# Feed-forward phase: down projection and second layernorm rescheduled to later slots of each group

A Trainium2 kernel in raw Bass, reviewed for correctness before it was run.

## The reference

~~~python
import numpy as np
import jax
import jax.numpy as jnp
def _softmax(x, axis=-1):
    return jax.nn.softmax(x, axis=axis)
def _gelu(x):
    return jax.nn.gelu(x, approximate=True)
def _silu(x):
    return jax.nn.silu(x)
def _sigmoid(x):
    return jax.nn.sigmoid(x)
def _layernorm(x, axis=-1, eps=1e-05):
    m = jnp.mean(x, axis=axis, keepdims=True)
    v = jnp.var(x, axis=axis, keepdims=True)
    return (x - m) / jnp.sqrt(v + eps)
def _scatter_add(tgt, idx, src, axis=0):
    return tgt.at[idx].add(src)
def _segment_sum(src, seg, n):
    return jax.ops.segment_sum(src, seg, n)
kernel_name = 'mk_seq_postln_d1_jaxref_r8_5413f3'
def setup_inputs(seed: int=0):
    np.random.seed(seed)
    _w = jnp.asarray
    def _L0_attn_setup():
        import jax, jax.numpy as jnp
        import numpy as np
        DIM = 256
        HEADS = 16
        DIM_HEAD = 128
        INNER = HEADS * DIM_HEAD
        def rotate_half(x):
            x1, x2 = jnp.split(x, 2, axis=-1)
            return jnp.concatenate((-x2, x1), axis=-1)
        def rotary_pos(n, dim_head, dtype):
            inv_freq = 1.0 / 10000.0 ** (jnp.arange(0, dim_head, 2, dtype=jnp.float32) / dim_head)
            seq = jnp.arange(n, dtype=jnp.float32)
            freqs = jnp.einsum('i,j->ij', seq, inv_freq)
            return jnp.concatenate((freqs, freqs), axis=-1).astype(dtype)
        def apply_rotary(pos, t):
            return t * jnp.cos(pos) + rotate_half(t) * jnp.sin(pos)
        key = jax.random.key(seed)
        ks = jax.random.split(key, 9)
        s = 0.02
        return {'x': jax.random.normal(ks[0], (2, 256, DIM), dtype=jnp.float32), 'Wq': jax.random.normal(ks[1], (DIM, INNER), dtype=jnp.float32) * s, 'bq': jnp.zeros((INNER,), dtype=jnp.float32), 'Wk': jax.random.normal(ks[2], (DIM, INNER), dtype=jnp.float32) * s, 'bk': jnp.zeros((INNER,), dtype=jnp.float32), 'Wv': jax.random.normal(ks[3], (DIM, INNER), dtype=jnp.float32) * s, 'bv': jnp.zeros((INNER,), dtype=jnp.float32), 'Wo': jax.random.normal(ks[4], (INNER, DIM), dtype=jnp.float32) * s, 'bo': jnp.zeros((DIM,), dtype=jnp.float32)}
    _L0_attn_in = _L0_attn_setup()
    def _L0_ffn_setup():
        import jax, jax.numpy as jnp
        import numpy as np
        HIDDEN = 256
        INTER = 1024
        B, S = (4, 128)
        def _qmatmul(x, w_int8, scale):
            y = jnp.einsum('bsh,ho->bso', x, w_int8.astype(x.dtype))
            return y * scale
        key = jax.random.key(seed)
        ks = jax.random.split(key, 7)
        x = jax.random.normal(ks[0], (B, S, HIDDEN), dtype=jnp.float32)
        w_gate = jax.random.randint(ks[1], (HIDDEN, INTER), -128, 128, dtype=jnp.int32).astype(jnp.int8)
        w_up = jax.random.randint(ks[2], (HIDDEN, INTER), -128, 128, dtype=jnp.int32).astype(jnp.int8)
        w_down = jax.random.randint(ks[3], (INTER, HIDDEN), -128, 128, dtype=jnp.int32).astype(jnp.int8)
        s_gate = jax.random.uniform(ks[4], (INTER,), dtype=jnp.float32) * 0.02 + 0.001
        s_up = jax.random.uniform(ks[5], (INTER,), dtype=jnp.float32) * 0.02 + 0.001
        s_down = jax.random.uniform(ks[6], (HIDDEN,), dtype=jnp.float32) * 0.02 + 0.001
        return {'x': x, 'w_gate': w_gate, 'w_up': w_up, 'w_down': w_down, 's_gate': s_gate, 's_up': s_up, 's_down': s_down}
    _L0_ffn_in = _L0_ffn_setup()
    _d = {'L0_attn_x': _L0_attn_in['x'], 'L0_attn_Wq': _L0_attn_in['Wq'], 'L0_attn_bq': _L0_attn_in['bq'], 'L0_attn_Wk': _L0_attn_in['Wk'], 'L0_attn_bk': _L0_attn_in['bk'], 'L0_attn_Wv': _L0_attn_in['Wv'], 'L0_attn_bv': _L0_attn_in['bv'], 'L0_attn_Wo': _L0_attn_in['Wo'], 'L0_attn_bo': _L0_attn_in['bo'], 'L0_ffn_w_gate': _L0_ffn_in['w_gate'], 'L0_ffn_w_up': _L0_ffn_in['w_up'], 'L0_ffn_w_down': _L0_ffn_in['w_down'], 'L0_ffn_s_gate': _L0_ffn_in['s_gate'], 'L0_ffn_s_up': _L0_ffn_in['s_up'], 'L0_ffn_s_down': _L0_ffn_in['s_down']}
    _x0 = _d['L0_attn_x']
    _d['L0_attn_x'] = jax.random.normal(jax.random.fold_in(jax.random.key(seed), 1), (4, 1024, 256), dtype=_x0.dtype)
    del _x0
    return _d
def reference(L0_attn_x, L0_attn_Wq, L0_attn_bq, L0_attn_Wk, L0_attn_bk, L0_attn_Wv, L0_attn_bv, L0_attn_Wo, L0_attn_bo, L0_ffn_w_gate, L0_ffn_w_up, L0_ffn_w_down, L0_ffn_s_gate, L0_ffn_s_up, L0_ffn_s_down):
    def _L0_attn_ref(x, Wq, bq, Wk, bk, Wv, bv, Wo, bo):
        import jax, jax.numpy as jnp
        import numpy as np
        DIM = 256
        HEADS = 16
        DIM_HEAD = 128
        INNER = HEADS * DIM_HEAD
        def rotate_half(x):
            x1, x2 = jnp.split(x, 2, axis=-1)
            return jnp.concatenate((-x2, x1), axis=-1)
        def rotary_pos(n, dim_head, dtype):
            inv_freq = 1.0 / 10000.0 ** (jnp.arange(0, dim_head, 2, dtype=jnp.float32) / dim_head)
            seq = jnp.arange(n, dtype=jnp.float32)
            freqs = jnp.einsum('i,j->ij', seq, inv_freq)
            return jnp.concatenate((freqs, freqs), axis=-1).astype(dtype)
        def apply_rotary(pos, t):
            return t * jnp.cos(pos) + rotate_half(t) * jnp.sin(pos)
        b, n, _ = x.shape
        scale = DIM_HEAD ** (-0.5)
        def proj(W, bias):
            t = x @ W + bias
            return t.reshape(b, n, HEADS, DIM_HEAD).transpose(0, 2, 1, 3)
        q = proj(Wq, bq) * scale
        k = proj(Wk, bk)
        v = proj(Wv, bv)
        pos = rotary_pos(n, DIM_HEAD, x.dtype)
        q = apply_rotary(pos, q)
        k = apply_rotary(pos, k)
        sim = jnp.einsum('bhid,bhjd->bhij', q, k)
        causal = jnp.triu(jnp.ones((n, n), dtype=bool), k=1)
        sim = jnp.where(causal, -jnp.finfo(sim.dtype).max, sim)
        attn = jax.nn.softmax(sim, axis=-1)
        out = jnp.einsum('bhij,bhjd->bhid', attn, v)
        out = out.transpose(0, 2, 1, 3).reshape(b, n, INNER)
        return out @ Wo + bo
    def _L0_ffn_ref(x, w_gate, w_up, w_down, s_gate, s_up, s_down):
        import jax, jax.numpy as jnp
        import numpy as np
        HIDDEN = 256
        INTER = 1024
        B, S = (4, 128)
        def _qmatmul(x, w_int8, scale):
            y = jnp.einsum('bsh,ho->bso', x, w_int8.astype(x.dtype))
            return y * scale
        gate = jax.nn.silu(_qmatmul(x, w_gate, s_gate))
        up = _qmatmul(x, w_up, s_up)
        fuse = gate * up
        return _qmatmul(fuse, w_down, s_down)
    x = L0_attn_x
    x = _layernorm(x + _L0_attn_ref(x, L0_attn_Wq, L0_attn_bq, L0_attn_Wk, L0_attn_bk, L0_attn_Wv, L0_attn_bv, L0_attn_Wo, L0_attn_bo), axis=-1)
    x = _layernorm(x + _L0_ffn_ref(x, L0_ffn_w_gate, L0_ffn_w_up, L0_ffn_w_down, L0_ffn_s_gate, L0_ffn_s_up, L0_ffn_s_down), axis=-1)
    return x
_drawn_inputs = setup_inputs
def setup_inputs(seed=0):
    import zlib
    import numpy as np
    out = dict(_drawn_inputs(seed))
    spreads = {'L0_attn_bq': (0.0, 0.8),
     'L0_attn_bk': (0.0, 0.8),
     'L0_attn_bv': (0.0, 0.1),
     'L0_attn_bo': (0.0, 0.1)}
    factors = {'L0_attn_Wq': 8.0, 'L0_attn_Wk': 8.0}
    for name, (base, spread) in spreads.items():
        noise = np.random.default_rng([zlib.crc32(name.encode()), seed]).standard_normal(out[name].shape)
        drawn = base * np.exp(spread * noise) if base else spread * noise
        out[name] = jnp.asarray(drawn.astype(out[name].dtype))
    for name, factor in factors.items():
        out[name] = (out[name] * factor).astype(out[name].dtype)
    return out
~~~

## The kernel before

This version passed the check below.

Parts that the change does not touch are left out, as marked.

~~~python
import numpy as np
import concourse.bass as bass
from concourse import mybir
F32, F32R, BF16, I8 = mybir.dt.float32, mybir.dt.float32r, mybir.dt.bfloat16, mybir.dt.int8
F16 = mybir.dt.float16
ACT, ALU, AX = mybir.ActivationFunctionType, mybir.AluOpType, mybir.AxisListType
B, N, DIM = 4, 1024, 256
H, D = 16, 128
P = 128
KT = DIM // P
NT = N // P
GQ = 512
TPG = GQ // P
HEADS = B * H
PAIRS = HEADS // 2
INTER = 1024
JT = INTER // P
FG = B * N // GQ
SCALE = D ** -0.5
EPS = 1e-5
MASKED = -1e33
WQKV = 3 * KT * P
UP = 2.0 ** 15
DOWN = 2.0 ** -16
X1_UP = 2.0 ** 11
def layer(nc, x_rows, x_cols, w_heads, bias_qk, bias_v, wo_heads, bias_o, wg8, wu8, wd8, s_gate, s_up,
          s_down, rope_cos, rope_sin, ident_in, mask_in, out):
    def sb(name, shape, dt=F32):
        return nc.alloc_sbuf_tensor(name, shape, dt)
    def pb(name, cols):
        return nc.alloc_psum_tensor(name, [P, cols], F32)
    def sem(name):
        return nc.alloc_semaphore(name)
    attn_d = nc.dram_tensor("attn_d", (B, P, NT, DIM), F32).ap()
    w_d = nc.dram_tensor("w_d", (H, P, 4 * KT * P), F16).ap()
    wv_d = nc.dram_tensor("wv_d", (H // 2, P, 4 * KT * P), F16).ap()
    wo_d = nc.dram_tensor("wo_d", (H // 2, P, 4 * DIM), F16).ap()
# ... lines 38 to 40 left out
    AT_X, AT_W, AT_WV, AT_QK, AT_OT, AT_END = 0, 16384, 24576, 28672, 61440, 77824
# ... lines 42 to 46 left out
    W = [at(AT_W + 4096 * i, f"W{t}", [P, 2, 2, KT, P]) for i, t in enumerate("AB")]
    WV = [at(AT_WV + 2048 * i, f"WV{t}", [P, 2, KT, 2, P]) for i, t in enumerate("AB")]
    QK = [at(AT_QK + 16384 * i, f"QK{t}", [P, 2, 2, N]) for i, t in enumerate("AB")]
    OT = [at(AT_OT + 8192 * i, f"OT{t}", [P, 2, N]) for i, t in enumerate("AB")]
    V = [sb(f"V{s}", [P, 2, NT, 2 * P], F16) for s in "AB"]
    WO = [sb(f"WO{s}", [P, 2, 2, DIM], F16) for s in "AB"]
# ... lines 53 to 58 left out
    PT = [sb(f"PT{g}", [P, TPG * (g + 1), 2, TPG, P], F16) for g in range(2)]
# ... lines 60 to 88 left out
    sum_down = sb("sum_down", [P, NT])
    s_prod = sb("s_prod", [P, JT])
    s_max = sb("s_max", [P, 1])
    f_down, f_up = sb("f_down", [P, 1]), sb("f_up", [P, 1])
# ... lines 93 to 99 left out
    w8, w32 = (x_raw[:, :, :].rearrange("p t n -> p (t n)")[:, 0:3 * KT * INTER // 4].bitcast(t)
               .rearrange("p (w n) -> p w n", w=3) for t in (I8, mybir.dt.int32))
    sg_t = sb("sg_t", [P, 2, JT])
    bo_b = sb("bo_b", [P, DIM])
    sd_b = x_raw[:, 1, N - DIM:]
# ... lines 105 to 110 left out
    S = [pb(f"S{i}", N) for i in range(3)]
    O = pb("O", GQ)
    X = pb("X", GQ)
# ... lines 114 to 231 left out
    def wait(e, s, value):
        if not (isinstance(value, int) and value <= 0):
            e.wait_ge(s, value)
    def n_has(n, project):
        return project and not (isinstance(n, int) and n + 2 >= HEADS)
    def output_of(n, par, s, out_proj):
        if not out_proj:
            return None
        slots = {3: 2, 5: 3} if par else {5: 0, 7: 1}
        return (n - par, slots[s]) if s in slots else None
    POOL_V0, POOL_V1 = {4: 1, 5: 2}, {7: 0}
    ATTEND = {0: [(0, 0), (0, 1), (0, 2), (0, 3)], 3: [(1, 0)], 4: [(1, 1), (1, 2), (1, 3)], 5: [(1, 4)],
              6: [(1, 5), (1, 6), (1, 7)]}
    def sequence_timelines(e, run):
        def four(first, next_x=None):
            run(first, 0, 0, True, True, True, True)
            run(first + 1, 1, 0, True, True, True, True)
            run(first + 2, 0, 1, True, True, True, True, next_x)
            run(first + 3, 1, 1, True, True, True, True, next_x)
        run(-1, 1, 1, False, False, True, False)
        run(0, 0, 0, True, False, True, False)
        run(1, 1, 0, True, True, True, False)
        run(2, 0, 1, True, True, True, True)
        run(3, 1, 1, True, True, True, True)
        for it in range(1, H // 4 - 1):
            four(it * 4)
        for b in range(0, B - 1):
            four(b * H + (H - 4), b + 1)
            for it in range(1, H // 4):
                four(b * H + it * 4 + (H - 4))
        run(HEADS - 4, 0, 0, True, True, True, True)
        run(HEADS - 3, 1, 0, True, True, True, True)
        run(HEADS - 2, 0, 1, True, True, True, True)
        run(HEADS - 1, 1, 1, True, True, False, True)
        run(HEADS, 0, 0, False, True, False, True)
    fuse = [at(AT_QK + 16384 * (i // 4) + 2048 * (i % 4), f"fuse{i}", [P, 2, GQ]) for i in range(8)]
    ffn_w = [at(AT_QK + o, f"ffn_w{i}", [P, KT * INTER])[:, :] for i, o in enumerate((8192, 12288, 24576))]
    x1T = [[at(AT_OT + o + 2048 * i, f"x1T{o}{i}", [P, KT, GQ]) for i in range(2)] for o in (4096, 12288)]
    def fuse_of(g, j):
        return fuse[(JT * g + j) % len(fuse)]
    fuse_f = [rot[:, 0, :], rot[:, 1, :], cos_t[:, 0:GQ], cos_t[:, GQ:]]
    silu = [swap[:, i, :] for i in range(4)]
    down_s = rot[:, 2:4, :].rearrange("p b (t c) -> p b t c", c=DIM)
    down_psum = [S[2][:, i * GQ:(i + 1) * GQ].rearrange("p (t c) -> p t c", c=DIM) for i in range(2)]
    w8_in, rows_in, w_ready, wd_ready, half_in = (
        sem(n) for n in ("w8_in", "rows_in", "w_ready", "wd_ready", "half_in"))
    s_abs, s_summed, s_scaled = (sem(n) for n in ("s_abs", "s_summed", "s_scaled"))
    summed, measured, averaged, eps_in, powed, shifted = (
        [sem(f"{n}{w}") for w in (1, 2)] for n in ("summed", "measured", "averaged", "eps_in", "powed", "shifted"))
    x1_done, y_done, out_done = (sem(n) for n in ("x1_done", "y_done", "out_done"))
    normalised = (x1_done, y_done)
    xt_up, xt_hi, xt_lo, gate_up, silued, fused, fuse_hi, fuse_lo, downed, down_read = (
        sem(n) for n in ("xt_up", "xt_hi", "xt_lo", "gate_up", "silued", "fused", "fuse_hi", "fuse_lo", "downed",
                         "down_read"))
    DOWN_AFTER = {0: [-2], 1: [-1], 2: [], 3: [0, 1], 4: [2], 5: [3], 6: [4], 7: [5]}
    DOWN_AFTER_FIRST = {5: [0], 6: [1], 7: [2]}
    TURN_AT = 4
    def gate_up_psum(g, j):
        two = [S[0][:, 0:GQ], S[0][:, GQ:]], [S[1][:, 0:GQ], S[1][:, GQ:]], [O[:, :], X[:, :]]
        return two[j % 2 if g == 0 else (j if j <= TURN_AT else j + 1) % 3]
    def last_in_banks(g, j):
        if g == 0:
            return j - 1
        return 8 * g + {0: -2, 1: -1, 2: 0}.get(j, 0) + (1 if g == 1 and j < 2 else 0) if j < 3 else \
            8 * g + {3: 1, 4: 2, 5: 4, 6: 5, 7: 3}[j]
    def turned(g, t):
        return (X if g == 0 else (O, X)[t])[:, :]
    late_rows = [x.rearrange("p (t c) -> p t c", c=DIM) for x in (
        flat(planes[:, :, :], "an").bitcast(F32), p_row[:, 0, :])]
    def rows(g, t, count=1):
        if g < 2:
            held = resid[:, g * TPG + t:g * TPG + t + count, :]
        elif g < 5:
            held = late_rows[0][:, (g - 2) * TPG + t:(g - 2) * TPG + t + count, :]
        elif g == 5:
            held = late_rows[1][:, t:t + count, :]
        else:
            held = resid[:, (g - 4) * TPG + t:(g - 4) * TPG + t + count, :]
        return held.rearrange("p a c -> p (a c)")
    def groups(run):
        for g in range(1, FG):
            for j in range(JT):
                run(g, g % 2, False, g < FG - 1, j)
    with nc.Block() as block:
        @block.sync
        def _(sp):
            sp.dma_start(bqk[:, :, :], bias_qk).then_inc(bias_in, 16)
            for half, loaded in ((0, x_first), (1, x_in)):
                sp.dma_start(halves(x_raw, None, half), x_cols[0][:, :, half * GQ:(half + 1) * GQ].rearrange(
                    "t p n -> p t n")).then_inc(loaded, 16)
            for dst, src in ((cos_t[:, :], rope_cos), (sin_t[:, :], rope_sin),
                             (rot[:, 0, 0:P], mask_in), (bv_t[:, :], bias_v), (sg_t[:, 0, :], s_gate),
                             (sg_t[:, 1, :], s_up), (bo_b[:, :], bias_o.to_broadcast([P, DIM]))):
                sp.dma_start(dst, src).then_inc(consts_in, 16)
            def run(n, par, vb, own, prev, project, out_proj, next_x=None):
                for s in range(8):
                    if s == 0 and prev:
                        turn(n - 1, 7)
                    if s > 0 and own:
# ... lines 331 to 390 left out
        def _(pool):
            def run(n, par, vb, own, prev, project, out_proj, next_x=None):
                m = n + 1
                for s in range(8):
# ... lines 395 to 436 left out
                    if n % H == H - 3 and n < HEADS - H and s >= 6:
                        b, half = n // H + 1, s - 6
                        pool.wait_ge(x_scaled, 2 * b + 2)
                        nc.gpsimd.tensor_scalar(halves(x_raw, None, half), halves(x_raw, None, half),
                                                sx[:, b % 2:b % 2 + 1], None, ALU.mult).then_inc(x_up, 1)
                    if next_x is not None and par == 0 and s in (3, 7):
                        half = s // 4
                        pool.wait_ge(x_hi, n_x(next_x, half))
# ... lines 445 to 467 left out
            def v_halves(pair, i):
                whole, tiles = v_sb[:, i, :].rearrange("p (t c) -> p t c", t=2), slice(2 * i, 2 * i + 2)
                k = 3 * (pair - H // 2) + i + 1
                pool.wait_ge(v_hi, 4 * pair + i + 1)
                pool.wait_ge(attended, n_att(2 * pair - 3, 1, 7))
                nc.gpsimd.tensor_copy(V[pair % 2][:, 0, tiles, :], whole).then_inc(vp_hi, 1)
                pool.wait_ge(vp_hi, k)
                nc.gpsimd.tensor_tensor(V[pair % 2][:, 1, tiles, :], whole, V[pair % 2][:, 0, tiles, :],
                                        ALU.subtract).then_inc(vp_lo, 1)
            def ffn_weights(piece):
                i, cols = piece // 2, slice((piece % 2) * INTER, (piece % 2 + 1) * INTER)
                if piece == 0:
                    pool.wait_ge(w8_in, 48)
                    pool.wait_ge(w_lo, n_w(H - 1, 1))
                    pool.wait_ge(wv_lo, H // 2)
                    pool.wait_ge(folded, H // 2)
                nc.gpsimd.tensor_copy(ffn_w[i][:, cols], w8[:, i, cols]).then_inc((w_ready, w_ready, wd_ready)[i], 1)
            def w_scale(m):
                pool.wait_ge(wq_scaled, 5 * m + 2)
                raw = w_raw[m % 2][:, :, :, :].rearrange("p q t c -> p (q t c)")
                nc.gpsimd.tensor_scalar(raw, raw, sw[:, m:m + 1], None, ALU.mult).then_inc(w_up, 1)
            def w_low(m, q):
                pool.wait_ge(w_hi, n_w(m, q))
                nc.gpsimd.tensor_tensor(W[m % 2][:, q, 1, :, :], w_raw[m % 2][:, q, :, :],
                                        W[m % 2][:, q, 0, :, :], ALU.subtract).then_inc(w_lo, 1)
            pool.wait_ge(consts_in, 16 * 7)
            for table in (cos_t, sin_t):
                nc.gpsimd.tensor_scalar(table[:, :], table[:, :], DOWN, None, ALU.mult).then_inc(tables, 1)
            pool.wait_ge(tables, 2)
            pool.wait_ge(w_lo, 2)
            pool.wait_ge(x_lo, 2)
            nc.gpsimd.memset(minus_half[:, :], -0.5).then_inc(half_in, 1)
            pool.wait_ge(half_in, 1)
            def inverse_root(w, g):
                pool.wait_ge(eps_in[w], g + 1)
                wait(pool, normalised[w], TPG * g)
                nc.gpsimd.tensor_tensor(rstd[:, w, :], var_eps[:, w, :], minus_half[:, :], ALU.pow
                                        ).then_inc(powed[w], 1)
            def group(g, par, first, more, j):
                pool.wait_ge(fuse_hi, 8 * g + (j + 1))
                nc.gpsimd.tensor_tensor(fuse_of(g, j)[:, 1, :], fuse_f[j % 4],
                                        fuse_of(g, j)[:, 0, :], ALU.subtract).then_inc(fuse_lo, 1)
                if more and j == 1:
                    inverse_root(0, g + 1)
                if not first and j == 4:
                    inverse_root(1, g - 1)
            sequence_timelines(pool, run)
            groups(group)
            pool.wait_ge(y_done, TPG * (FG - 1))
            for half in range(2):
                two = slice(2 * half, 2 * half + 2)
                pool.wait_ge(eps_in[1], FG + half)
                nc.gpsimd.tensor_tensor(rstd[:, 1, two], var_eps[:, 1, two], minus_half[:, two], ALU.pow
                                        ).then_inc(powed[1], 1)
        @block.scalar
        def _(act):
            copy = lambda o, i: nc.scalar.activation(o, i, ACT.Copy)
            def x_high(b, half):
                if b == 0:
                    act.wait_ge(x_scaled, 2)
                    nc.scalar.activation(halves(xT, 0, half), halves(x_raw, None, half), ACT.Copy,
                                         scale=sx[:, 0:1]).then_inc(x_hi, 1)
                else:
                    act.wait_ge(x_up, 2 * (b - 1) + half + 1)
                    copy(halves(xT, 0, half), halves(x_raw, None, half)).then_inc(x_hi, 1)
            def w_high(m, q):
                into, raw = (a.rearrange("p t c -> p (t c)") for a in (W[m % 2][:, q, 0], w_raw[m % 2][:, q]))
                if m == 0:
                    act.wait_ge(wq_scaled, 2)
                    nc.scalar.activation(into, raw, ACT.Copy, scale=sw[:, 0:1]).then_inc(w_hi, 1)
                else:
                    act.wait_ge(w_up, m)
                    if m > 1:
                        act.wait_ge(w_kept[m % 2], n_two(m - 2))
                    copy(into, raw).then_inc(w_hi, 1)
            def load_w(m):
                wait(act, w_lo, n_w(m - 2, 1) if m > 1 else 0)
                act.dma_start(w_raw[m % 2][:, :, :, :], qk_part(w_heads[m])).then_inc(W_in[m % 2], 16)
            def load_w_halves(m):
                act.wait_ge(chunked, n_four(m - 2, 3))
                for i in range(2):
                    act.wait_ge(w_kept[i], n_two(H - 2 + i))
                act.dma_start(W[m % 2][:, :, :, :, :].rearrange("p q a t c -> p (q a t c)"), w_d[m % H]
                              ).then_inc(w_loaded[m % 2], 16)
            def wv_high(pair):
                if pair == 0:
                    act.wait_ge(scaled, 3)
                    nc.scalar.activation(by_head(0, 0), wv_raw[0][:, :, :, :], ACT.Copy, scale=sv[:, 0:1]).then_inc(wv_hi, 1)
                else:
# ... lines 557 to 590 left out
            def run(n, par, vb, own, prev, project, out_proj, next_x=None):
                m, nxt = n + 1, 1 - par
                for s in range(8):
# ... lines 594 to 609 left out
                    if s < 4 and project:
                        chunk_out(n, m, s)
                    if next_x is not None and par == 0 and s in (2, 5):
                        act.wait_ge(chunked, n_four(m, s // 4 * 2 + 1))
                        x_high(next_x, s // 4)
# ... lines 615 to 651 left out
                    if par == 1 and s == 6 and n > H:
                        load_wo_halves(n // 2)
                    if next_x is not None and s % 2 == 0 and par == 0:
                        two = slice(s, s + 2)
                        act.wait_ge(added, n_added(n - (H - 2), 3))
                        act.dma_start(attn_d[(next_x + 2) % B][:, two, :], half_resid(next_x)[:, two, :]
                                      ).then_inc(attn_out, 16)
                    if next_x is not None and s % 2 == 1 and par == 1:
                        two = slice(s - 1, s + 1)
                        act.wait_ge(attn_out, next_x * 64)
# ... lines 662 to 708 left out
                act.wait_ge(maxed, n_scored(n, s))
                nc.scalar.activation(row_psum(n, s)[:, 0:cols], p_row[:, k % 2, 0:cols], ACT.Exp,
                                     bias=neg_max[:, s:s + 1], scale=-1.0,
                                     accum_out=row_sum[:, s:s + 1]).then_inc(exped, 1)
            def probs_high(n, s):
                k, cols = n_row(n, s), (s + 1) * P
                act.wait_ge(recip_ok, k + 1)
                wait(act, turned_in[k % 3], 16 * (k // 3))
                nc.scalar.activation(row_halves(n, s)[:, 0], row_psum(n, s)[:, 0:cols].rearrange(
                    "p (j q) -> p j q", q=P), ACT.Copy, scale=recip[:, s:s + 1]).then_inc(high, 1)
            def chunk_out(n, m, c):
                act.wait_ge(chunked, n_four(m, c))
                if c == 0:
                    if m < H:
                        act.wait_ge(wq_scaled, 5 * m + 4)
                    else:
                        act.wait_ge(batched, n_batched(m, 5))
                wait(act, rot_done, n_four(m - 1, c))
                for lo, hi in ((0, D // 2), (D // 2, 0)):
                    nc.scalar.activation(swap[lo:lo + D // 2, c, :], row_psum(n, c)[hi:hi + D // 2, GQ:], ACT.Identity,
                                         bias=bqx[hi:hi + D // 2, m // H % 2, c % 2, m % H:m % H + 1]).then_inc(chunk_sb, 1)
            def fuse_high(g, j):
                act.wait_ge(fused, 8 * g + (j + 1))
                wait(act, downed, 8 * g + (j + 1) - len(fuse))
                copy(fuse_of(g, j)[:, 0, :], fuse_f[j % 4]).then_inc(fuse_hi, 1)
            def normalise(w, g):
                act.wait_ge(shifted[w], g + 1)
                for t in range(TPG):
                    normal(w, g, t)
            def normal(w, g, t):
                nc.scalar.activation(rows(g, t), rows(g, t), ACT.Identity, bias=shift[:, w, t:t + 1],
                                     scale=rstd[:, w, t:t + 1]).then_inc(normalised[w], 1)
            def x1T_high(g, par, t):
                act.wait_ge(xt_up, KT * g + (t + 1))
                nc.scalar.activation(x1T[par][0][:, t, :], turned(g, t), ACT.Copy, scale=X1_UP).then_inc(xt_hi, 1)
            def group(g, par, first, more, j):
                act.wait_ge(gate_up, 16 * g + (2 * j + 1))
                if first and j == 0:
                    act.wait_ge(s_scaled, 5)
                wait(act, fused, 8 * g + (j - 3))
                nc.scalar.activation(silu[j % 4], gate_up_psum(g, j)[0], ACT.Silu,
                                     scale=sg_t[:, 0, j:j + 1]).then_inc(silued, 1)
                if more and j == 3:
                    normalise(0, g + 1)
                if not first and j == 6:
                    normalise(1, g - 1)
                if j > 0:
                    fuse_high(g, j - 1)
                elif g > 0:
                    fuse_high(g - 1, JT - 1)
                if more and j == TURN_AT + 1 and not first:
                    for t in range(KT):
                        x1T_high(g + 1, 1 - par, t)
            sequence_timelines(act, run)
            for t in range(KT):
                x1T_high(1, 1, t)
            groups(group)
            fuse_high(FG - 1, JT - 1)
        @block.vector
        def _(dve):
            sub = lambda o, a, b: nc.vector.tensor_tensor(o, a, b, ALU.subtract)
            ts, stt = nc.vector.tensor_scalar, nc.vector.scalar_tensor_tensor
            def weigh_w(m):
                dve.wait_ge(W_in[m % 2], n_two(m))
                wait(dve, wq_summed, m - 1)
                nc.vector.tensor_reduce(wq_max[:, m % 2:m % 2 + 1], w_raw[m % 2][:, :, :, :].rearrange("p q t c -> p (q t c)"),
                                        AX.X, ALU.max, apply_absolute_value=True).then_inc(wq_abs, 1)
            def take_w(m):
                dve.wait_ge(wq_summed, m + 1)
                ts(gw[:, m:m + 1], w_sum(m), 1e-9, 1.0 / UP, ALU.max, ALU.mult).then_inc(wq_scaled, 1)
            def scale_w(m):
                one = slice(m, m + 1)
                dve.wait_ge(wq_scaled, 5 * m + 1)
                nc.vector.reciprocal(sw[:, one], gw[:, one]).then_inc(wq_scaled, 1)
                dve.wait_ge(x_scaled, 2)
                ts(one_x[:, :], gw[:, one], gx[:, 0:1], None, ALU.mult).then_inc(wq_scaled, 1)
                dve.wait_ge(wq_scaled, 5 * m + 2)
                ts(bqx[:, 0, :, m], bqk[:, :, m], sx[:, 0:1], sw[:, one], ALU.mult, ALU.mult).then_inc(wq_scaled, 1)
                dve.wait_ge(wq_scaled, 5 * m + 3)
                stt(to_score[:, 0, one], one_x[:, :], -SCALE / DOWN ** 2, one_x[:, :], ALU.mult, ALU.mult
                    ).then_inc(wq_scaled, 1)
            def weigh_v(pair):
                dve.wait_ge(WV_in[pair % 2], n_two(pair))
                nc.vector.tensor_reduce(wv_max[:, :, pair], wv_raw[pair % 2][:, :, :, :].rearrange("p h t c -> p t h c"), AX.XY,
                                        ALU.max, apply_absolute_value=True).then_inc(w_abs, 1)
                dve.wait_ge(w_abs, pair + 1)
                dve.wait_ge(xmaxed, 3)
                wait(dve, bounded, pair - 1)
                nc.vector.tensor_tensor(bprod[:, pair % 2, :], wv_max[:, :, pair], xmax[:, 0, :], ALU.mult
# ... lines 798 to 1104 left out
                    dve.wait_ge(measured[w], TPG * g + (t + 1))
                    wait(dve, shifted[w], g)
                    dve.nop(nofuse=True)
                    nc.vector.bn_aggr(mv[:, w, t, :], stats[:, w, t, :]).then_inc(averaged[w], 1)
                dve.wait_ge(averaged[w], TPG * g + TPG)
                wait(dve, powed[w], g)
                nc.vector.tensor_scalar(var_eps[:, w, :], mv[:, w, :, 1], EPS, None, ALU.add).then_inc(eps_in[w], 1)
            def shifts(w, g):
                dve.wait_ge(powed[w], g + 1)
                wait(dve, normalised[w], TPG * g)
                stt(shift[:, w, :], mv[:, w, :, 0], -1.0, rstd[:, w, :], ALU.mult, ALU.mult).then_inc(shifted[w], 1)
            def first_sums(g):
                if g == 2:
                    dve.wait_ge(late_in, 48)
                if g == FG - 2:
                    dve.wait_ge(added, n_added(HEADS, 3))
                for pair in range(2):
                    first_sum(g, pair)
            def first_sum(g, pair):
                two = rows(g, 2 * pair, 2)
                dve.wait_ge(bo_added, H // 2)
                nc.vector.tensor_tensor(two.rearrange("p (a c) -> p a c", a=2), two.rearrange(
                    "p (a c) -> p a c", a=2), by_two(bo_b[:, :]), ALU.add).then_inc(summed[0], 1)
            def down_scaled(g):
                for pair in range(2):
                    dve.wait_ge(downed, 8 * g + JT)
                    dve.wait_ge(summed[1], 2 * g)
                    dve.wait_ge(s_scaled, 3)
                    nc.vector.tensor_tensor(down_s[:, pair, :, :], down_psum[pair], by_two(sd_b),
                                            ALU.mult).then_inc(down_read, 1)
            def second_sum(g, pair):
                two = rows(g, 2 * pair, 2)
                dve.wait_ge(down_read, 2 * g + (pair + 1))
                dve.wait_ge(x1_done, TPG * g + TPG)
                nc.vector.tensor_tensor(two, two, down_s[:, pair, :, :].rearrange("p t c -> p (t c)"),
                                        ALU.add).then_inc(summed[1], 1)
            def second_sums(g):
                for pair in range(2):
                    second_sum(g, pair)
            def x1T_low(g, par, t):
                dve.wait_ge(xt_hi, KT * g + (t + 1))
                stt(x1T[par][1][:, t, :], turned(g, t), X1_UP, x1T[par][0][:, t, :], ALU.mult, ALU.subtract
                    ).then_inc(xt_lo, 1)
            def group(g, par, first, more, j):
                if j == 2 and not first:
                    down_scaled(g - 1)
                dve.wait_ge(gate_up, 16 * g + (2 * j + 2))
                dve.wait_ge(silued, 8 * g + (j + 1))
                wait(dve, fuse_lo, 8 * g + (j - 3))
                nc.vector.scalar_tensor_tensor(fuse_f[j % 4], gate_up_psum(g, j)[1], sg_t[:, 1, j:j + 1],
                                               silu[j % 4], ALU.mult, ALU.mult).then_inc(fused, 1)
                if more and j == 0:
                    first_sums(g + 1)
                if more and j == 1:
                    moments(0, g + 1)
                if not first and j == 2:
                    second_sums(g - 1)
                if more and j == 2:
                    shifts(0, g + 1)
                if not first and j == 4:
                    moments(1, g - 1)
                if not first and j == 5:
                    shifts(1, g - 1)
                if more and j == TURN_AT + 1 and not first:
                    for t in range(KT):
                        x1T_low(g + 1, 1 - par, t)
            def last_half(half):
                g, two = FG - 1, slice(2 * half, 2 * half + 2)
                dve.wait_ge(half_downed, half + 1)
                dve.wait_ge(summed[1], 2 * g + half)
                nc.vector.tensor_tensor(down_s[:, half, :, :], down_psum[half], by_two(sd_b),
                                        ALU.mult).then_inc(down_read, 1)
                second_sum(g, half)
                for t in (2 * half, 2 * half + 1):
                    dve.wait_ge(summed[1], 2 * g + half + 1)
                    dve.wait_ge(averaged[1], TPG * g)
                    dve.nop(nofuse=True)
                    nc.vector.bn_stats(stats[:, 1, t, :], rows(g, t)).then_inc(measured[1], 1)
                for t in (2 * half, 2 * half + 1):
                    dve.wait_ge(measured[1], TPG * g + (t + 1))
                    dve.wait_ge(y_done, TPG * g)
                    dve.nop(nofuse=True)
                    nc.vector.bn_aggr(mv[:, 1, t, :], stats[:, 1, t, :]).then_inc(averaged[1], 1)
                dve.wait_ge(averaged[1], TPG * g + 2 * half + 2)
                dve.wait_ge(powed[1], g)
                nc.vector.tensor_scalar(var_eps[:, 1, two], mv[:, 1, two, 1], EPS, None, ALU.add).then_inc(eps_in[1], 1)
            sequence_timelines(dve, run)
            for i in (1, 2, 3):
                add_output(HEADS, i)
            for t in range(KT):
                x1T_low(1, 1, t)
            groups(group)
            for half in range(2):
                last_half(half)
            for t in range(TPG):
                dve.wait_ge(powed[1], FG + t // 2)
                nc.vector.tensor_scalar(rows(FG - 1, t), rows(FG - 1, t), mv[:, 1, t, 0:1], rstd[:, 1, t:t + 1],
                                        ALU.subtract, ALU.mult).then_inc(y_done, 1)
        @block.tensor
        def _(pe):
            mm = nc.tensor.matmul
            def sum_w(m):
                pe.wait_ge(wq_abs, m + 1)
                if m == 0:
                    pe.wait_ge(ones_in, 1)
                    pe.wait_ge(babs_in, 1)
# ... lines 1211 to 1235 left out
            def attend(h, g, j):
                buf = V[(h >> 1) % 2]
                if j == 0:
                    v_whole(pe, h >> 1)
                    wait(pe, o_lo, n_group(h, g) - 1)
                    for k in range(n_row(h, TPG * g + 1), n_row(h, TPG * g + 4)):
                        pe.wait_ge(turned_in[k % 3], 16 * (k // 3 + 1))
                first, last_j = max(0, j - TPG * g), TPG * (g + 1) - 1
                who = slice(h % 2 * P, (h % 2 + 1) * P)
                for z, (pv, pp) in enumerate(((0, 0), (1, 0), (0, 1))):
                    last = mm(O[:, first * P:], buf[:, pv, j, who],
                              PT[g][:, j, pp, first:, :].rearrange("p i q -> p (i q)"),
                              start=j == 0 and z == 0, stop=j == last_j and z == 2)
                last.then_inc(attended, 1)
# ... lines 1250 to 1275 left out
            def run(n, par, vb, own, prev, project, out_proj, next_x=None):
# ... lines 1277 to 1350 left out
                for s in range(8):
# ... lines 1352 to 1374 left out
                    i = v_group(n, par, s)
                    if i is not None:
                        values(i)
                    if n == HEADS - 1 and s in (1, 7):
# ... lines 1379 to 1386 left out
            def x1_transposes(g, t):
# ... lines 1388 to 1392 left out
                                               ident[:, :])
                last.then_inc(xt_up, 1)
            def down(g, j, tiles=range(TPG)):
                pe.wait_ge(fuse_lo, 8 * g + (j + 1))
                if j == 0 and g == 0:
                    pe.wait_ge(xt_lo, KT)
                    pe.wait_ge(wd_ready, 2)
                elif j == 0:
                    pe.wait_ge(down_read, 2 * g)
                for i in tiles:
                    for part in range(2):
                        last = mm(down_psum[i // 2][:, i % 2, :], fuse_of(g, j)[:, part, i * P:(i + 1) * P],
                                  ffn_w[2].rearrange("p (j c) -> p j c", j=JT)[:, j, :],
                                  start=j == 0 and part == 0 and i % 2 == 0,
                                  stop=j == JT - 1 and part == 1 and i % 2 == 1)
                return last
            def group(g, par, first, more, j):
                if j == 0:
                    pe.wait_ge(xt_lo, KT * g + KT)
                if j == 7 and more and not first:
                    pe.wait_ge(xt_lo, KT * (g + 1) + KT)
                wait(pe, silued, last_in_banks(g, j))
                wait(pe, fused, last_in_banks(g, j))
                for u in range(2):
                    for t in range(KT):
                        for part in range(2):
                            last = mm(gate_up_psum(g, j)[u],
                                      ffn_w[u].rearrange("p (t c) -> p t c", t=KT)[:, t, j * P:(j + 1) * P],
                                      x1T[par][part][:, t, :], start=t == 0 and part == 0,
                                      stop=t == KT - 1 and part == 1)
                    last.then_inc(gate_up, 1)
                for dj in DOWN_AFTER_FIRST.get(j, ()) if first else DOWN_AFTER[j]:
                    down(*((g, dj) if dj >= 0 else (g - 1, dj + JT))).then_inc(downed, 1)
                if more and j == TURN_AT and not first:
                    pe.wait_ge(silued, 8 * g + 3)
                    pe.wait_ge(fused, 8 * g + 3)
                    for t in range(KT):
                        x1_transposes(g + 1, t)
            sum_w(0)
            sum_x(0)
            sequence_timelines(pe, run)
            for i in (2, 3):
                output(HEADS, i)
                down(0, 1 + i).then_inc(downed, 1)
            down(0, 5).then_inc(downed, 1)
            pe.wait_ge(o_lo, n_group(HEADS - 1, 1))
            pe.wait_ge(added, n_added(HEADS, 3))
            for t in range(KT):
                x1_transposes(1, t)
            groups(group)
            for half in range(2):
                for j in (JT - 2, JT - 1):
                    last = down(FG - 1, j, (2 * half, 2 * half + 1))
                last.then_inc(half_downed, 1)
def rope_tables():
    inv = (1.0 / 10000.0 ** (np.arange(0, D, 2, dtype=np.float32) / np.float32(D))).astype(np.float32)
    f = (np.arange(N, dtype=np.float32)[:, None] * inv[None, :]).astype(np.float32)
    f = np.concatenate([f, f], axis=1).T.astype(np.float64)
    sign = np.where(np.arange(D) < D // 2, -1.0, 1.0)[:, None]
    return np.cos(f).astype(np.float32), (sign * np.sin(f)).astype(np.float32)
def kernel(**inputs):
    import concourse.bacc as _bacc
    from concourse.bass_utils import run_bass_kernel_spmd as _run
    a = {k.split("_", 1)[1]: np.asarray(v) for k, v in inputs.items()}
    x = a["attn_x"]
    cos, sin = rope_tables()
    def heads(w):
        return w.reshape(KT, P, H, P).transpose(2, 1, 0, 3)
    def words(w):
        return np.ascontiguousarray(w.transpose(1, 0, 2)).reshape(P, -1).view(np.int32)
    arrays = {
        "x_rows": x.reshape(B, NT, P, DIM).transpose(0, 2, 1, 3),
        "x_cols": x.transpose(0, 2, 1).reshape(B, KT, P, N),
        "w_heads": np.stack([heads(a["attn_Wq"]), heads(a["attn_Wk"]), heads(a["attn_Wv"])], axis=2
                            ).reshape(H, P, WQKV),
        "bias_qk": np.stack([a["attn_bq"].reshape(H, P).T, a["attn_bk"].reshape(H, P).T], axis=1),
        "bias_v": a["attn_bv"].reshape(H, P).T,
        "wo_heads": a["attn_Wo"].reshape(H // 2, 2, P, DIM).transpose(0, 2, 1, 3).reshape(H // 2, P, 2 * DIM),
        "bias_o": a["attn_bo"].reshape(1, DIM),
        "wg8": words(a["ffn_w_gate"].reshape(KT, P, INTER)),
        "wu8": words(a["ffn_w_up"].reshape(KT, P, INTER)),
        "wd8": words(a["ffn_w_down"].reshape(JT, P, DIM)),
        "s_gate": a["ffn_s_gate"].reshape(JT, P).T,
        "s_up": a["ffn_s_up"].reshape(JT, P).T,
        "s_down": a["ffn_s_down"].reshape(1, DIM),
        "rope_cos": cos,
        "rope_sin": sin,
        "ident_in": np.eye(P, dtype=np.float32),
        "mask_in": np.triu(np.full((P, P), MASKED, np.float32), k=1),
    }
    nc = _bacc.Bacc("TRN2", target_bir_lowering=False, num_devices=1)
    feed, args = {}, {}
    for name, v in arrays.items():
        v = np.ascontiguousarray(v)
        feed[f"in_{name}"] = v
        args[name] = nc.dram_tensor(f"in_{name}", v.shape, mybir.dt.from_np(v.dtype), kind="ExternalInput").ap()
    args["out"] = nc.dram_tensor("out", (B * N, DIM), F32, kind="ExternalOutput").ap()
# ... lines 1490 to 1493 left out
~~~

## The change

The change moves the down projection of each feed-forward group one slot later, so that TensorE meets fused halves that have been ready for longer and waits less on `fuse_lo`. Three of the eight down steps of a group now run under the next group's gate and up matmuls instead of two, and the final drain does three steps per half. The second residual sum, its moments, the inverse root, the shift and the normalisation of the previous group move to later slots to follow the later end of the down projection.

~~~diff
--- before.py
+++ after.py
@@ -282,9 +282,9 @@
     normalised = (x1_done, y_done)
     xt_up, xt_hi, xt_lo, gate_up, silued, fused, fuse_hi, fuse_lo, downed, down_read = (
         sem(n) for n in ("xt_up", "xt_hi", "xt_lo", "gate_up", "silued", "fused", "fuse_hi", "fuse_lo", "downed",
                          "down_read"))
-    DOWN_AFTER = {0: [-2], 1: [-1], 2: [], 3: [0, 1], 4: [2], 5: [3], 6: [4], 7: [5]}
+    DOWN_AFTER = {0: [-3], 1: [-2], 2: [-1], 3: [], 4: [0, 1], 5: [2], 6: [3], 7: [4]}
     DOWN_AFTER_FIRST = {5: [0], 6: [1], 7: [2]}
     TURN_AT = 4
     def gate_up_psum(g, j):
         two = [S[0][:, 0:GQ], S[0][:, GQ:]], [S[1][:, 0:GQ], S[1][:, GQ:]], [O[:, :], X[:, :]]
@@ -508,9 +508,9 @@
                 nc.gpsimd.tensor_tensor(fuse_of(g, j)[:, 1, :], fuse_f[j % 4],
                                         fuse_of(g, j)[:, 0, :], ALU.subtract).then_inc(fuse_lo, 1)
                 if more and j == 1:
                     inverse_root(0, g + 1)
-                if not first and j == 4:
+                if not first and j == 6:
                     inverse_root(1, g - 1)
             sequence_timelines(pool, run)
             groups(group)
             pool.wait_ge(y_done, TPG * (FG - 1))
@@ -749,9 +749,9 @@
                 nc.scalar.activation(silu[j % 4], gate_up_psum(g, j)[0], ACT.Silu,
                                      scale=sg_t[:, 0, j:j + 1]).then_inc(silued, 1)
                 if more and j == 3:
                     normalise(0, g + 1)
-                if not first and j == 6:
+                if not first and j == 7:
                     normalise(1, g - 1)
                 if j > 0:
                     fuse_high(g, j - 1)
                 elif g > 0:
@@ -1145,9 +1145,9 @@
                 dve.wait_ge(xt_hi, KT * g + (t + 1))
                 stt(x1T[par][1][:, t, :], turned(g, t), X1_UP, x1T[par][0][:, t, :], ALU.mult, ALU.subtract
                     ).then_inc(xt_lo, 1)
             def group(g, par, first, more, j):
-                if j == 2 and not first:
+                if j == 3 and not first:
                     down_scaled(g - 1)
                 dve.wait_ge(gate_up, 16 * g + (2 * j + 2))
                 dve.wait_ge(silued, 8 * g + (j + 1))
                 wait(dve, fuse_lo, 8 * g + (j - 3))
@@ -1156,15 +1156,15 @@
                 if more and j == 0:
                     first_sums(g + 1)
                 if more and j == 1:
                     moments(0, g + 1)
-                if not first and j == 2:
+                if not first and j == 4:
                     second_sums(g - 1)
                 if more and j == 2:
                     shifts(0, g + 1)
-                if not first and j == 4:
+                if not first and j == 6:
                     moments(1, g - 1)
-                if not first and j == 5:
+                if not first and j == 7:
                     shifts(1, g - 1)
                 if more and j == TURN_AT + 1 and not first:
                     for t in range(KT):
                         x1T_low(g + 1, 1 - par, t)
@@ -1433,16 +1433,15 @@
             sequence_timelines(pe, run)
             for i in (2, 3):
                 output(HEADS, i)
                 down(0, 1 + i).then_inc(downed, 1)
-            down(0, 5).then_inc(downed, 1)
             pe.wait_ge(o_lo, n_group(HEADS - 1, 1))
             pe.wait_ge(added, n_added(HEADS, 3))
             for t in range(KT):
                 x1_transposes(1, t)
             groups(group)
             for half in range(2):
-                for j in (JT - 2, JT - 1):
+                for j in (JT - 3, JT - 2, JT - 1):
                     last = down(FG - 1, j, (2 * half, 2 * half + 1))
                 last.then_inc(half_downed, 1)
 def rope_tables():
     inv = (1.0 / 10000.0 ** (np.arange(0, D, 2, dtype=np.float32) / np.float32(D))).astype(np.float32)
~~~

## The check

The check is the build for the chip, then a run in the instruction-level simulator with its race detector on. The run must end, and the outputs must be finite and agree with the reference within bounds. The ways it can end:

A. it passes
B. a data race: two accesses to the same memory (SBUF, PSUM or DRAM) that nothing orders, a PSUM bank conflict among them
C. a semaphore race: a wait that different increments can meet, or an increment or clear that is not ordered with a wait and can change what the wait sees
D. deadlock or hang: instructions wait on each other for ever, whether the build finds the cycle, the simulator stops, or the run times out
E. NaN or inf turns up in an output or on the way
F. wrong values: finite, but they differ from the reference by more than the check allows
G. a read of memory that was never written or still holds another tile's data, or an access out of bounds
H. the build refuses the kernel: no space, an operand or instruction that the hardware rules do not allow, or a check of the builder such as low-precision accumulation
I. the chip stops the program with an error

## The review, before the run

**Down steps, counted.** Group 0 runs 0–2 from `DOWN_AFTER_FIRST`, then 3 and 4 in the tail loop. Steps 5, 6 and 7 come from group 1 at j = 0, 1, 2. Each later group runs 0–4 itself and 5–7 in the next. The drain covers `(JT - 3, JT - 2, JT - 1)` for the last group. No step is lost or doubled, and order per group is kept, so the start and stop flags still fall on the first and last matmul.

**S[2] banks.** `down(g, 0)` now runs at PE j = 4 and waits `down_read` ≥ 2g. DVE gives that in `down_scaled(g - 1)` at j = 3, after `downed` ≥ 8g, which PE reaches at j = 2. There is no cycle, and read and rewrite are ordered.

**fuse slots.** `fuse_high(g, j)` waits `downed` ≥ 8g + j + 1 - 8. Of the late slots, `fuse_high(g, 5)` on ACT at j = 6 needs `down(g-1, 5)` from PE j = 0. Safe.

**down_s.** It is written at DVE j = 3 and read by `second_sums` at j = 4. The next write waits `summed[1]`. Safe.

**S[0], S[1], O, X.** `gate_up_psum`, `last_in_banks` and the transposes at `TURN_AT` are untouched. Their `silued`, `fused` and `xt_lo` waits still cover each reuse.

**rows, layouts, numerics.** No row buffer is reused between the old and new slots, and no operand changes shape or dtype. Only order changes.

**Second layernorm chain: least trust.** Moments are on DVE at j = 6, the root on Pool at j = 6, the shift on DVE at j = 7 and the normalisation on ACT at j = 7. Each engine takes its stream in order; the Trainium skill's PSUM page calls the ScalarE, VectorE and GpSimd queues strict FIFO.

Take g = 1:

- ACT at j = 6 ends with `fuse_high(1, 5)`, so `fuse_hi` is 14.
- ACT at j = 7 issues the Silu, then `normalise(1, g - 1)`, and only after that `fuse_high(g, j - 1)`, which is `fuse_high(1, 6)`.
- `normalise(1, 0)` starts with `act.wait_ge(shifted[w], g + 1)`, so it needs `shifted[1]` ≥ 1.
- That increment comes from `shifts(1, 0)` on DVE at j = 7, which first does `dve.wait_ge(powed[w], g + 1)`, so it needs `powed[1]` ≥ 1.
- That increment comes from `inverse_root(1, 0)` on Pool. It now sits under `j == 6`, behind `pool.wait_ge(fuse_hi, 8 * g + (j + 1))`, which is `fuse_hi` ≥ 15.
- The 15th increment is `fuse_high(1, 6)`, queued on ACT behind the blocked `normalise`.

The cycle is ACT → DVE → Pool → ACT, with no other source for these counts in the shown code. The per-group counts, such as `wait(dve, shifted[w], g)`, leave no room for an extra increment from the omitted lines.

The old slots avoided this. Pool at j = 4 needed `fuse_high(g, 4)`, which ACT issues at j = 5, and `normalise` came at j = 6. The first layernorm keeps the same distance: Pool j = 1, DVE j = 2, ACT j = 3. A root at Pool slot k needs ACT slot k + 1 complete, so the normalisation must come at k + 2 or later, or after `fuse_high` within slot k + 1. The new pair is k = 6 and slot 7, with `normalise` first.

**What else runs on.** PE proceeds into group 2, completes `down(1, 5)` with `fuse_lo` = 14, and stops at `down(1, 6)`, which needs 15. DVE stays in `shifts`. Nothing can release the cycle. It is met in the first trip of `groups`, before any second-layernorm output exists.

**Earlier failure.** Everything up to group 1, j = 7 keeps its orderings, so a race or bad value before the stall looks unlikely.

Chances: A 2%, B 1%, C 1%, D 94%, E 0.5%, F 0.5%, G 0.5%, H 0.5%, I 0%.

Forecast: D

## The result

The version deadlocked.

~~~text
DeadlockException: Deadlock detected!
simulate(): machine quiescent with 31 timeline(s) still parked — deadlock:
  core 0 I-10089: parked on SemWait { wait: SyncWait { sync_type: semaphore, id: 209, ant_name: Some("shifted2"), wait_mode: sem_ge_imm, wait_value: Some(1), wait_reg: None }, receive_overhead_ns: 8 }
  core 0 I-10090: parked on DeviceAcquire { device: Engine { engine: Activation, component: WAIT_STAGE }, role: OTHER, parts: DeviceParts { mask: 65535, mode: 0 } }
  core 0 I-10091: parked on DeviceAcquire { device: Engine { engine: Activation, component: WAIT_STAGE }, role: OTHER, parts: DeviceParts { mask: 65535, mode: 0 } }
  core 0 I-10092: parked on DeviceAcquire { device: Engine { engine: Activation, component: WAIT_STAGE }, role: OTHER, parts: DeviceParts { mask: 65535, mode: 0 } }
  core 0 I-10094: parked on DeviceAcquire { device: Engine { engine: Activation, component: WAIT_STAGE }, role: OTHER, parts: DeviceParts { mask: 65535, mode: 0 } }
  core 0 I-1744: parked on SemWait { wait: SyncWait { sync_type: semaphore, id: 211, ant_name: Some("y_done"), wait_mode: sem_ge_imm, wait_value: Some(4), wait_reg: None }, receive_overhead_ns: 0 }
  core 0 I-18125: parked on SemWait { wait: SyncWait { sync_type: semaphore, id: 207, ant_name: Some("powed2"), wait_mode: sem_ge_imm, wait_value: Some(1), wait_reg: None }, receive_overhead_ns: 7 }
  core 0 I-18128: parked on DeviceAcquire { device: Engine { engine: DVE, component: WAIT_STAGE }, role: OTHER, parts: DeviceParts { mask: 65535, mode: 0 } }
  core 0 I-31525: parked on DeviceAcquire { device: Engine { engine: PE, component: WAIT_STAGE }, role: OTHER, parts: DeviceParts { mask: 65535, mode: 0 } }
  core 0 I-31525: parked on SemWait { wait: SyncWait { sync_type: semaphore, id: 220, ant_name: Some("fuse_lo"), wait_mode: sem_ge_imm, wait_value: Some(15), wait_reg: None }, receive_overhead_ns: 29 }
  core 0 I-31526: parked on DeviceAcquire { device: Engine { engine: PE, component: WAIT_STAGE }, role: OTHER, parts: DeviceParts { mask: 65535, mode: 0 } }
  core 0 I-31527: parked on DeviceAcquire { device: Engine { engine: PE, component: WAIT_STAGE }, role: OTHER, parts: DeviceParts { mask: 65535, mode: 0 } }
  core 0 I-31528: parked on DeviceAcquire { device: Engine { engine: PE, component: WAIT_STAGE }, role: OTHER, parts: DeviceParts { mask: 65535, mode: 0 } }
  core 0 I-31529: parked on DeviceAcquire { device: Engine { engine: PE, component: WAIT_STAGE }, role: OTHER, parts: DeviceParts { mask: 65535, mode: 0 } }
[cut]
~~~

## The repair

A later version passed the same check. Against the failing version:

~~~diff
--- before.py
+++ after.py
@@ -742,26 +742,26 @@
                 act.wait_ge(xt_up, KT * g + (t + 1))
                 nc.scalar.activation(x1T[par][0][:, t, :], turned(g, t), ACT.Copy, scale=X1_UP).then_inc(xt_hi, 1)
             def group(g, par, first, more, j):
                 act.wait_ge(gate_up, 16 * g + (2 * j + 1))
                 if first and j == 0:
                     act.wait_ge(s_scaled, 5)
                 wait(act, fused, 8 * g + (j - 3))
                 nc.scalar.activation(silu[j % 4], gate_up_psum(g, j)[0], ACT.Silu,
                                      scale=sg_t[:, 0, j:j + 1]).then_inc(silued, 1)
+                if j > 0:
+                    fuse_high(g, j - 1)
+                elif g > 0:
+                    fuse_high(g - 1, JT - 1)
                 if more and j == 3:
                     normalise(0, g + 1)
                 if not first and j == 7:
                     normalise(1, g - 1)
-                if j > 0:
-                    fuse_high(g, j - 1)
-                elif g > 0:
-                    fuse_high(g - 1, JT - 1)
                 if more and j == TURN_AT + 1 and not first:
                     for t in range(KT):
                         x1T_high(g + 1, 1 - par, t)
             sequence_timelines(act, run)
             for t in range(KT):
                 x1T_high(1, 1, t)
             groups(group)
             fuse_high(FG - 1, JT - 1)
         @block.vector
~~~

## Which parts matter

Each of these was run through the same check:

- only the part of the repair at lines 751 to 751 (from `if more and j == 3:`) of the failing version: failed with a data race ("RaceCondition: Single-core race (core 0) / WRITE(fuse0_61) without proper synchronization with prior op WRITE(fuse0_61) which is Activation instruction #2020, but this WRITE is only synchronized with Activation instructions through #2017. / Prior Instruction I-9994 : ACT Activation wait:S[fused]>=1 out=[dt.float16@fuse0_61_set:[[1024, 128], [1, 512]]] in=[dt.float32@rot_set:[[2048, 128], [1, 512]], 0, 1, 0] func=ActivationFunctionType.Copy  update:S[fuse_hi]++1")
- only the part of the repair at lines 755 to 758 (from `if j > 0:`) of the failing version: deadlocked, as before

## Why

The fault is the order inside one slot of the ScalarE `group`, after the second layernorm chain was moved. The changed lines that meet are `if not first and j == 6:` before `inverse_root(1, g - 1)` on Pool, `if not first and j == 7:` before `shifts(1, g - 1)` on DVE, and `if not first and j == 7:` before `normalise(1, g - 1)` on ScalarE. The line `fuse_high(g, j - 1)` did not move, and it stands after `normalise`.

Take g = 1, the first trip of `groups`, in code order on each engine:

- ScalarE, j = 7: the Silu, then `normalise(1, 0)`, then `fuse_high(1, 6)`. By the end of j = 6 it has issued `fuse_high(1, 5)`, so `fuse_hi` is 14.
- Pool, j = 6: `pool.wait_ge(fuse_hi, 8 * g + (j + 1))`, which is 15, then the subtract, then `inverse_root(1, 0)`.
- DVE, j = 7: the fused multiply, then `shifts(1, 0)`.

`normalise(1, 0)` waits for `shifted[1]` ≥ 1, which DVE gives in `shifts`. DVE waits for `powed[1]` ≥ 1, which Pool gives in `inverse_root`. Pool waits for the 15th `fuse_hi`, which ScalarE gives in `fuse_high(1, 6)`, behind its own blocked wait.

The tool shows the two ends of this. I-10089 waits for "shifted2" ≥ 1, with Activation instructions queued behind it, and I-18125 waits for "powed2" ≥ 1. PE waits for "fuse_lo" ≥ 15, which is `down(1, 6)`, run by group 2 at j = 1. It needs `8 * g + (j + 1)` = 15, the Pool subtract that never starts. The wait for "y_done" ≥ 4 needs the four tiles of `normalise(1, 0)`; the message does not name its engine. The list is cut, so Pool's wait on `fuse_hi` is read from the code, not from the tool.

The old slots had Pool at j = 4, which needs `fuse_high(g, 4)` from ScalarE j = 5, and `normalise` at j = 6, so the count arrived one slot earlier.

The repair moves the four lines of the `fuse_high` block above both `normalise` calls. In slot 7 ScalarE now issues `fuse_high(1, 6)` ahead of `normalise(1, 0)`. That needs `fused` ≥ 15, from DVE j = 6, and `downed` ≥ 7, from PE at j = 1 of group 1; by the shown code neither depends on `normalise(1, 0)`. `fuse_hi` reaches 15, Pool, DVE and ScalarE follow in turn, and the cycle is gone. No wait is dropped and no count changes, so this is a cure, not a silenced check.

The repair's two parts are the two halves of one move, and neither works alone. The inserted lines without the deletion run every in-slot `fuse_high` twice, and the run ended in a race between two writes of `fuse0_61`. The deletion without the insertion leaves only the final `fuse_high(FG - 1, JT - 1)` in the shown code. That run also deadlocked; its message is not shown. By the code it must stall for a different reason, since the shown code then never raises `fuse_hi` for earlier steps.

The move also puts `normalise(0, g + 1)` behind `fuse_high(g, 2)`. That was not part of the cycle: of the `fuse_hi` counts, its root on Pool j = 1 stands behind that of `fuse_high(g, 1)`, issued at ScalarE j = 2. By the code, moving `normalise(1, g - 1)` alone below the block would also break this cycle (not run). The changes to `DOWN_AFTER`, the tail and the drain are untouched by the repair and passed with it.

## On a chip

By the code a chip would hang in the same place, since the cycle is made of semaphore waits on engines whose queues the Trainium skill's PSUM page calls strict FIFO; its page on debugging hangs lists unsatisfiable semaphore waits as a cause of hangs and describes an execution timeout as the outcome. No chip run is shown.

## The review in hindsight

The review was right in letter and cause. The deciding step was to treat the slot number as too coarse and read the order inside it: ScalarE at j = 7 "issues the Silu, then `normalise(1, g - 1)`, and only after that `fuse_high(g, j - 1)`". It then turned Pool's wait under `j == 6` into a number, `fuse_hi` ≥ 15, and found that the 15th increment is that very `fuse_high(1, 6)`.

Its prediction that PE stops at `down(1, 6)`, which needs 15, agrees with the parked "fuse_lo" wait of 15, and its two predicted waits on `shifted[1]` and `powed[1]` are both in the message. The rule it drew, that `normalise` must come at k + 2 or after `fuse_high` within slot k + 1, is what the repair does. The comparison with the first layernorm's unbroken distance is a useful cross-check. No real flaw shows in the steps that led to the forecast.

## What to carry to other kernels

When work is moved between slots of a software pipeline, write down for each engine which increment its slot waits for and in which slot, and at which line of it, that increment is issued. Here ScalarE issues the count for step j one slot later, so a chain that passes through Pool at slot 6 could not be awaited in slot 7 ahead of that issue. Compare the distance with a sister chain that still works, and when an instruction is moved to repair it, move it whole: both halves of this move failed alone.
